# A change to a kernel

A Trainium2 kernel in Tile. Each change is traced through the code before it is run; then its result is given, and at the end why.

## The kernel

This version passes the check below.

~~~python
from contextlib import ExitStack, contextmanager
import concourse.bass as bass
import concourse.tile as tile
from concourse import mybir
from concourse.bass import ts
from concourse.masks import make_identity
from concourse._compat import with_exitstack
F32 = mybir.dt.float32
I32 = mybir.dt.int32
U32 = mybir.dt.uint32
AF = mybir.ActivationFunctionType
ALU = mybir.AluOpType
AX = mybir.AxisListType
P = 128
KW = 4
EPS = 1e-5
MASKED = -(2.0**117)
@with_exitstack
def gated_xattn_moe(
    ctx: ExitStack,
    tc: tile.TileContext,
    x: bass.AP,
    xT: bass.AP,
    kvT: bass.AP,
    seg: bass.AP,
    g_both: bass.AP,
    wqg: bass.AP,
    wkv: bass.AP,
    wo: bass.AP,
    wo_out: bass.AP,
    w1: bass.AP,
    b1: bass.AP,
    w2: bass.AP,
    b2: bass.AP,
    out: bass.AP,
    B: int,
    LKV: int,
):
    nc = tc.nc
    NTOK, D = x.shape
    E = b2.shape[0]
    F = b1.shape[1] * P
    NT = NTOK // P
    KD = D // P
    NF = F // P
    H, HD = 16, 16
    TPB = NT // B
    GMAX = 2
    sizes = [2, 2, 1, 1, 1, 1] + [2] * ((NT - 8) // 2)
    RAMP = 5
    GROUPS = [(sum(sizes[:i]), n) for i, n in enumerate(sizes)]
    EDGE = KW - 1
    LKW = LKV + 2 * EDGE
    TOPK = 2
    CAP = NTOK + P
    ROW = D + 2 * E
    NS = (NTOK * TOPK + E * (P - 1)) // P
    PE, SP = mybir.EngineType.PE, mybir.EngineType.SP
    SYNC = mybir.DependencyInfo(mybir.DependencyClass.Sync, mybir.DependencyReason.DATA)
    ORDER = mybir.DependencyInfo(mybir.DependencyClass.NoSync, mybir.DependencyReason.DATA)
    @contextmanager
    def in_order(*engines):
        traced = nc.cur_bb.bb.instructions
        old = {i.name for i in traced}
        yield
        for i in nc.cur_bb.bb.instructions:
            if i.name not in old and i.engine in (engines or (mybir.EngineType.DVE,)):
                if i.engine in order:
                    tc.add_manual_dep(i, order[i.engine].name, ORDER, reason="in this order")
                order[i.engine] = i
    order = {}
    def surely(tiles):
        return max(0, -((E * (P - 1) - TOPK * P * tiles) // P))
    NW = max(NS - surely(NT), surely(RAMP))
    const = ctx.enter_context(tc.tile_pool(name="const", bufs=1))
    dram = ctx.enter_context(tc.tile_pool(name="dram", bufs=1, space=bass.MemoryType.DRAM))
    near = [dram.tile([P + EDGE, 2 * D], F32, name=f"near{b}") for b in range(B)]
    every = dram.tile([B * LKW, 2 * D], F32, name="every")
    xs = dram.tile([E * CAP + P, ROW], F32, name="xs")
    xv = x.rearrange("(b p j) d -> b p j d", p=P, j=TPB)
    ov = out[0:NTOK].rearrange("(b p j) d -> b p j d", p=P, j=TPB)
    w2_sb = const.tile([P, E * NF, D], F32, name="w2_sb")
    early = w2_sb[:, (E - 2) * NF :, :].rearrange("p f d -> p (f d)")
    taken = [0]
    def early_tile(n, pattern, **sizes):
        taken[0] += n
        return early[:, taken[0] - n : taken[0]].rearrange(pattern, **sizes)
    DG = D + E
    seg_i = const.tile([P, NT], I32, name="seg_i")
    nc.sync.dma_start(out=seg_i, in_=seg)
    src0 = early_tile(KD * P, "p (k c) -> p k c", k=KD)
    nc.sync.dma_start(out=src0, in_=kvT[:, :, EDGE : EDGE + P])
    wkv_sb = early_tile(KD * 2 * D, "p (k d) -> p k d", k=KD)
    nc.scalar.dma_start(out=wkv_sb, in_=wkv)
    wqg_in = early_tile(KD * DG, "p (k d) -> p k d", k=KD)
    nc.scalar.dma_start(out=wqg_in, in_=wqg)
    xT_sb = const.tile([P, NT, KD, P], F32, name="xT_sb")
    x_sb = const.tile([P, NT, D], F32, name="x_sb")
    gates = const.tile([P, 2], F32, name="gates")
    nc.scalar.dma_start(out=gates, in_=g_both.partition_broadcast(P))
    wo_sb = const.tile([P, KD, DG], F32, name="wo_sb")
    wo_o = early_tile(KD * D, "p (k d) -> p k d", k=KD)
    src_rest = early_tile(KD * (B - 1) * P, "p (k b c) -> p k b c", k=KD, b=B - 1)
    def behind(i, *others, dep=ORDER):
        for other in others:
            tc.add_manual_dep(i, other.name, dep, reason="not in the way")
    def load_xT(b):
        return nc.sync.dma_start(out=xT_sb[:, ts(b, TPB)], in_=xT[:, ts(b, TPB)]).ins
    def load_x(b):
        return nc.sync.dma_start(out=x_sb[:, ts(b, TPB), :], in_=xv[b]).ins
    first_loads = [load_xT(0), load_x(0)]
    nc.scalar.dma_start(out=wo_o, in_=wo_out)
    nc.scalar.dma_start(out=wo_sb[:, :, 0:D], in_=wo)
    ident = const.tile([P, P], F32, name="ident")
    make_identity(nc, ident)
    all_one = const.tile([P, P], F32, name="all_one")
    nc.vector.memset(all_one, 1.0)
    upto = const.tile([P, P], F32, name="upto")
    nc.gpsimd.affine_select(
        out=upto,
        in_=all_one,
        pattern=[[1, P]],
        compare_op=ALU.is_gt,
        fill=0.0,
        base=0,
        channel_multiplier=-1,
    )
    lowere = const.tile([P, E, E], F32, name="lowere")
    nc.gpsimd.memset(lowere, 0.0)
    for e in range(E):
        nc.gpsimd.memset(lowere[:, e, 0 : e + 1], 1.0)
    def iota_f(name, shape, pattern, base=0, cm=0):
        t_i = const.tile(shape, I32, name=name + "_i")
        nc.gpsimd.iota(t_i, pattern=pattern, base=base, channel_multiplier=cm)
        t_f = const.tile(shape, F32, name=name)
        nc.gpsimd.tensor_copy(t_f, t_i)
        return t_f
    NJ = NTOK // P
    eid = iota_f("eid", [P, E], [[1, E]])
    ebase = iota_f("ebase", [P, E], [[CAP, E]])
    pbase = iota_f("pbase", [P, E], [[CAP, E]], cm=1)
    jfull = iota_f("jfull", [P, NJ], [[P, NJ]], base=P)
    jany = iota_f("jany", [P, NJ], [[P, NJ]], base=1)
    sid = iota_f("sid", [P, NS], [[1, NS]])
    srow = iota_f("srow", [P, NS], [[P, NS]])
    tokid = const.tile([P, NT + 1], I32, name="tokid")
    nc.gpsimd.iota(
        tokid[:, 0:NT].rearrange("p (b j) -> p b j", j=TPB),
        pattern=[[P * TPB, B], [1, TPB]],
        base=0,
        channel_multiplier=TPB,
    )
    nc.gpsimd.iota(tokid[:, NT : NT + 1], pattern=[[0, 1]], base=NTOK, channel_multiplier=1)
    padrow = const.tile([P, ROW], F32, name="padrow")
    nc.gpsimd.memset(padrow, 0.0)
    nc.gpsimd.tensor_copy(
        padrow[:, D:ROW].rearrange("p (e c) -> p e c", c=2)[:, :, 1].bitcast(I32),
        tokid[:, NT : NT + 1].to_broadcast([P, E]),
    )
    seg_f = const.tile([P, NT], F32, name="seg_f")
    nc.vector.tensor_copy(seg_f, seg_i)
    neg = const.tile([P, NT, KW], F32, name="neg")
    for o in range(KW):
        nc.vector.tensor_scalar(
            neg[:, :, KW - 1 - o], seg_f, float(o), MASKED, ALU.is_lt, ALU.mult
        )
    win = const.tile([P, NT], F32, name="win")
    nc.vector.tensor_scalar(win, seg_f, 0.0, float(LKV - 1 + EDGE), ALU.max, ALU.min)
    top = const.tile([P, 1], F32, name="top")
    nc.vector.tensor_reduce(top, win, AX.X, ALU.max)
    idx_near = const.tile([P, NT], I32, name="idx_near")
    nc.vector.tensor_scalar(idx_near, win, float(P - 1), None, ALU.min)
    idx_every = const.tile([P, NT], I32, name="idx_every")
    for b in range(B):
        nc.vector.tensor_scalar(
            idx_every[:, ts(b, TPB)], win[:, ts(b, TPB)], float(b * LKW), None, ALU.add
        )
    def project(kv, psum, src, n, table, first, name, after=None):
        pkv = psum.tile([P, 2 * D], F32, tag="m", name=f"pkv_{name}")
        for k in range(KD):
            nc.tensor.matmul(
                pkv[0:n], src[:, k, 0:n], wkv_sb[:, k, :], start=(k == 0), stop=(k == KD - 1)
            )
        i = nc.scalar.copy(kv[0:n], pkv[0:n]).ins
        if after is not None:
            behind(i, after)
        nc.sync.dma_start(out=table[first : first + n, :], in_=kv[0:n])
    def project_near(kv, psum, src, b, after=None):
        project(kv, psum, src, P, near[b], EDGE, f"near{b}", after)
        queue = nc.scalar if b == 0 else nc.sync
        return queue.dma_start(
            out=near[b][0:EDGE, :].unsqueeze(0),
            in_=kv[0:1, :].unsqueeze(1).to_broadcast([1, EDGE, 2 * D]),
        ).ins
    def gather(out, table, rows, idx):
        return nc.gpsimd.indirect_dma_start(
            out=out.rearrange("p o d -> p (o d)"),
            out_offset=None,
            in_=bass.AP(
                tensor=table.tensor,
                offset=table.offset,
                ap=[[2 * D, rows], [1, 2 * D]],
            ),
            in_offset=bass.IndirectOffsetOnAxis(ap=idx, axis=0),
        ).ins
    def gather_near(out, t):
        return gather(out, near[t // TPB], P + EDGE, idx_near[:, t : t + 1])
    def moments(mv, x, name):
        st = stat.tile([P, 6], F32, tag="st", name=f"st_{name}")
        nc.vector.bn_stats(st, x)
        nc.vector.bn_aggr(mv, st)
    mhalf = const.tile([P, max(GMAX, TPB)], F32, name="mhalf")
    nc.gpsimd.memset(mhalf, -0.5)
    def rsqrt(rs, mv, n, name, times=1.0, after=()):
        v = stat.tile([P, n], F32, tag=f"v{n}", name=f"v_{name}")
        i = nc.gpsimd.tensor_scalar(v, mv[:, :, 1], times, times * EPS, ALU.mult, ALU.add).ins
        behind(i, *after)
        return nc.gpsimd.tensor_tensor(rs, v, mhalf[:, 0:n], ALU.pow).ins
    rsa = const.tile([P, NT], F32, name="rsa")
    def normalise_first(b, after=()):
        mv = stat.tile([P, TPB, 2], F32, tag="mva", name=f"mva_{b}")
        for j in range(TPB):
            moments(mv[:, j, :], x_sb[:, b * TPB + j, :], f"a{b}_{j}")
        rsqrt(rsa[:, ts(b, TPB)], mv, TPB, f"a{b}", times=float(HD), after=after)
    stat = ctx.enter_context(tc.tile_pool(name="stat", bufs=3))
    far = const.tile([1, 1], I32, name="far")
    kv_first = early_tile(2 * D, "p (o d) -> p o d", o=1)[:, 0, :]
    wqg_sb = const.tile([P, KD, DG], F32, name="wqg_sb")
    tg = const.tile([P, 2], F32, name="tg")
    with tc.tile_pool(
        name="ps_t", bufs=1, space=bass.MemoryType.PSUM
    ) as ps_t:
        with in_order(PE, mybir.EngineType.DVE):
            ptop = ps_t.tile([1, P], F32, tag="ptop", name="ptop")
            seen_top = nc.tensor.transpose(ptop, top, ident).ins
            for load in first_loads:
                behind(load, seen_top, dep=SYNC)
            far_f = const.tile([1, 1], F32, name="far_f")
            nc.vector.tensor_reduce(far_f, ptop, AX.X, ALU.max)
            nc.vector.tensor_copy(far, far_f)
            stored = project_near(kv_first, ps_t, src0, 0)
            pg = ps_t.tile([P, DG], F32, tag="pg", name="pg")
            for k in range(KD):
                nc.tensor.matmul(pg, all_one, wqg_in[:, k, :], start=(k == 0), stop=(k == KD - 1))
            nc.vector.scalar_tensor_tensor(
                wqg_sb,
                pg.unsqueeze(1).to_broadcast([P, KD, DG]),
                -1.0 / D,
                wqg_in,
                ALU.mult,
                ALU.add,
            )
        nc.scalar.activation(tg, gates, AF.Tanh)
        pwg = ps_t.tile([P, KD, E], F32, tag="pwg", name="pwg")
        for m in range(KD):
            for k in range(KD):
                i = nc.tensor.matmul(
                    pwg[:, m, :],
                    wo_o[:, k, ts(m, P)],
                    wqg_sb[:, k, D:DG],
                    start=(k == 0),
                    stop=(k == KD - 1),
                ).ins
        nc.scalar.activation(wo_sb[:, :, D:DG], pwg, AF.Copy, scale=tg[:, 0:1])
    behind(load_x(1), stored)
    for b in range(1, B):
        nc.sync.dma_start(
            out=src_rest[:, :, b - 1, :], in_=kvT[:, :, b * LKW + EDGE : b * LKW + EDGE + P]
        )
    far_v = nc.values_load(
        far,
        min_val=0,
        max_val=LKV - 1 + EDGE,
        skip_runtime_bounds_check_because="clipped above",
    )
    def project_all():
        with tc.tile_pool(name="tab", bufs=2) as tab, tc.tile_pool(
            name="ps_t", bufs=2, space=bass.MemoryType.PSUM
        ) as ps_t:
            for b in range(B):
                for r in range(0, LKW, P):
                    n = min(P, LKW - r)
                    first = b * LKW + r
                    src = tab.tile([P, KD, P], F32, tag="src", name=f"src_{first}")
                    nc.sync.dma_start(out=src[:, :, 0:n], in_=kvT[:, :, first : first + n])
                    kv = tab.tile([P, 2 * D], F32, tag="kv", name=f"kv_{first}")
                    project(kv, ps_t, src, n, every, first, f"all{first}")
    def layers(is_near):
        order.clear()
        with ExitStack() as inner:
            _layers(inner, is_near)
    def _layers(ctx, is_near):
        def pool(name, bufs, psum=False):
            space = {"space": bass.MemoryType.PSUM} if psum else {}
            return ctx.enter_context(tc.tile_pool(name=name, bufs=bufs, **space))
        keep = pool("keep", 1)
        gat = pool("gat", 3)
        att = pool("att", 2)
        small = pool("small", 3)
        gate = pool("gate", 2)
        ffn = pool("ffn", 3)
        ps_m = pool("ps_m", 2, True)
        ps_q = pool("ps_q", 2, True)
        ps_x = pool("ps_x", 1, True)
        ps_h = pool("ps_h", 2, True)
        ps_y = pool("ps_y", 1, True)
        run = keep.tile([P, NT + 1, E], F32, name="run")
        nc.vector.memset(run[:, 0, :], 0.0)
        scatters, reads = [], []
        def scatter(rows, where):
            i = nc.gpsimd.indirect_dma_start(
                out=xs,
                out_offset=bass.IndirectOffsetOnAxis(ap=where, axis=0),
                in_=rows,
                in_offset=None,
            ).ins
            for other in scatters + reads:
                tc.declare_no_dep(i, other, reason="rows of their own")
            scatters.append(i)
        def reads_rows(i, done):
            for other in scatters[:done]:
                tc.add_manual_dep(i, other.name, SYNC, reason="rows of any scatter so far")
            for other in scatters[done:]:
                tc.declare_no_dep(i, other, reason="rows of their own")
            reads.append(i)
        gathered, ops, asked, seen, exps, mvs, logits = {}, {}, {}, {}, {}, {}, {}
        group_of = {t: (g, t - t0) for g, (t0, n) in enumerate(GROUPS) for t in range(t0, t0 + n)}
        def rows_of(t):
            gt = gat.tile([P, KW, 2 * D], F32, tag="g", name=f"g_{t}")
            if is_near:
                i = gather_near(gt, t)
            else:
                i = gather(gt, every, B * LKW, idx_every[:, t : t + 1])
            gathered[t] = gt
            return i
        def stage_ask(t):
            pq = ps_q.tile([P, DG], F32, tag="q", name=f"pq_{t}")
            for k in range(KD):
                nc.tensor.matmul(
                    pq, xT_sb[:, t, k, :], wqg_sb[:, k, :], start=(k == 0), stop=(k == KD - 1)
                )
            asked[t] = small.tile([P, E], F32, tag="asked", name=f"asked_{t}")
            nc.scalar.copy(asked[t], pq[:, D:DG])
            ops[t] = pq
        def stage_attend(t):
            pq = ops.pop(t)
            gt = gathered.pop(t)
            prod = att.tile([P, KW, D], F32, tag="prod", name=f"prod_{t}", bufs=3)
            sc = small.tile([P, KW, H], F32, tag="sc", name=f"sc_{t}")
            seen[t] = nc.vector.tensor_tensor(
                prod, pq[:, 0:D].unsqueeze(1).to_broadcast([P, KW, D]), gt[:, :, 0:D], ALU.mult
            ).ins
            nc.vector.tensor_reduce(
                sc.rearrange("p o h -> p (o h)"),
                prod.rearrange("p o (h d) -> p (o h) d", d=HD),
                AX.X,
                ALU.add,
            )
            yield
            nc.vector.tensor_tensor(
                sc, sc, neg[:, t, :].unsqueeze(2).to_broadcast([P, KW, H]), ALU.add
            )
            mx = small.tile([P, H], F32, tag="mx", name=f"mx_{t}")
            nc.vector.tensor_reduce(mx, sc.rearrange("p o h -> p h o"), AX.X, ALU.max)
            nc.vector.tensor_tensor(
                sc, sc, mx.unsqueeze(1).to_broadcast([P, KW, H]), ALU.subtract
            )
            ex = small.tile([P, KW, H], F32, tag="ex", name=f"ex_{t}")
            exps[t] = nc.scalar.activation(ex, sc, AF.Exp, scale=rsa[:, t : t + 1]).ins
            yield
            sm = small.tile([P, H], F32, tag="sm", name=f"sm_{t}")
            nc.vector.tensor_reduce(sm, ex.rearrange("p o h -> p h o"), AX.X, ALU.add)
            rc = small.tile([P, H], F32, tag="rc", name=f"rc_{t}")
            nc.vector.reciprocal(rc, sm)
            pr = small.tile([P, KW, H], F32, tag="pr", name=f"pr_{t}")
            nc.vector.tensor_tensor(
                pr, ex, rc.unsqueeze(1).to_broadcast([P, KW, H]), ALU.mult
            )
            yield
            v = att.tile([P, KW, D], F32, tag="prod", name=f"v_{t}", bufs=3)
            nc.vector.tensor_tensor(
                v.rearrange("p o (h d) -> p o h d", d=HD),
                gt[:, :, D : 2 * D].rearrange("p o (h d) -> p o h d", d=HD),
                pr.unsqueeze(3).to_broadcast([P, KW, H, HD]),
                ALU.mult,
            )
            if t + 1 < RAMP:
                ops[t] = v
                yield
                return
            nc.vector.tensor_add(v[:, 0:2, :], v[:, 0:2, :], v[:, 2:4, :])
            ao = att.tile([P, 1, D], F32, tag="ao", name=f"ao_{t}")
            nc.vector.tensor_add(ao[:, 0, :], v[:, 0, :], v[:, 1, :])
            ops[t] = ao
            yield
        def stage_out(t):
            ao = ops.pop(t)
            pa = ps_m.tile([P, KD, P], F32, tag="m", name=f"pa_{t}")
            parts = ao.shape[1]
            traced = len(nc.cur_bb.bb.instructions)
            for k in range(KD):
                for o in range(parts):
                    if parts == 1:
                        nc.tensor.transpose(pa[:, k, :], ao[:, o, ts(k, P)], ident)
                    else:
                        nc.tensor.matmul(
                            pa[:, k, :],
                            ao[:, o, ts(k, P)],
                            ident,
                            start=(o == 0),
                            stop=(o == parts - 1),
                        )
            if RAMP <= t and t + 1 in seen:
                for i in nc.cur_bb.bb.instructions[traced:]:
                    if i.engine == PE:
                        behind(i, seen[t + 1])
            aoT = att.tile([P, KD, P], F32, tag="aoT", name=f"aoT_{t}")
            nc.scalar.copy(aoT, pa)
            po = ps_m.tile([P, DG], F32, tag="m", name=f"po_{t}")
            for k in range(KD):
                nc.tensor.matmul(
                    po, aoT[:, k, :], wo_sb[:, k, :], start=(k == 0), stop=(k == KD - 1)
                )
            nc.vector.scalar_tensor_tensor(
                x_sb[:, t, :], po[:, 0:D], tg[:, 0:1], x_sb[:, t, :], ALU.mult, ALU.add
            )
            g, j = group_of[t]
            if j == 0:
                mvs[g] = stat.tile([P, GMAX, 2], F32, tag="mv", name=f"mv_{g}")
                logits[g] = gate.tile([P, GMAX, E], F32, tag="lg", name=f"lg_{g}")
            nc.vector.tensor_tensor(logits[g][:, j, :], po[:, D:DG], asked.pop(t), ALU.add)
            moments(mvs[g][:, j, :], x_sb[:, t, :], f"b{t}")
        def stage_route(g):
            t0, GT = GROUPS[g]
            tiles = slice(t0, t0 + GT)
            for b in range(t0 // TPB, (t0 + GT - 1) // TPB + 1):
                c0, c1 = max(t0, b * TPB), min(t0 + GT, (b + 1) * TPB)
                stores.append(
                    nc.sync.dma_start(
                        out=ov[b, :, c0 - b * TPB : c1 - b * TPB, :], in_=x_sb[:, c0:c1, :]
                    ).ins
                )
            row = gate.tile([P, GMAX, ROW], F32, tag="rows", name=f"rows_{g}", bufs=3)[:, 0:GT]
            row_meta = row[:, :, D:ROW].rearrange("p t (e c) -> p t e c", c=2)
            best = gate.tile([P, GMAX, E], F32, tag="best", name=f"best_{g}")[:, 0:GT]
            which = gate.tile([P, GMAX, E], U32, tag="which", name=f"which_{g}")[:, 0:GT]
            lg = logits.pop(g)[:, 0:GT]
            for j in range(GT):
                nc.vector.max(best[:, j, :], lg[:, j, :])
                nc.vector.max_index(which[:, j, :], best[:, j, :], lg[:, j, :])
            ex = gate.tile([P, GMAX, E], F32, tag="exg", name=f"exg_{g}")[:, 0:GT]
            nc.vector.tensor_tensor(
                ex, lg, best[:, :, 0:1].to_broadcast([P, GT, E]), ALU.subtract
            )
            hot = gate.tile([P, GMAX, TOPK, E], F32, tag="hot", name=f"hot_{g}")[:, 0:GT]
            nc.vector.tensor_tensor(
                hot,
                which[:, :, 0:TOPK].unsqueeze(3).to_broadcast([P, GT, TOPK, E]),
                eid.unsqueeze(1).unsqueeze(1).to_broadcast([P, GT, TOPK, E]),
                ALU.is_equal,
            )
            pick = gate.tile([P, GMAX, E], F32, tag="pick", name=f"pick_{g}")[:, 0:GT]
            nc.vector.tensor_add(pick, hot[:, :, 0, :], hot[:, :, 1, :])
            for j in range(GT):
                t = t0 + j
                nc.vector.tensor_add(run[:, t + 1, :], run[:, t, :], pick[:, j, :])
            pp = ps_m.tile([P, GT * E], F32, tag="m", name=f"pp_{g}")
            nc.tensor.matmul(
                pp, upto, pick.rearrange("p t e -> p (t e)"), start=True, stop=False
            )
            nc.tensor.matmul(
                pp,
                all_one,
                run[:, tiles, :].rearrange("p t e -> p (t e)"),
                start=False,
                stop=True,
            )
            mv = mvs.pop(g)[:, 0:GT, :]
            rs = stat.tile([P, GMAX], F32, tag="rs", name=f"rs_{g}")[:, 0:GT]
            nm = stat.tile([P, GMAX], F32, tag="nm", name=f"nm_{g}")[:, 0:GT]
            root = rsqrt(rs, mv, GT, f"b{g}")
            if t0 == RAMP - 1:
                for i in scatters[-TOPK * GROUPS[g - 1][1] // 2 :]:
                    behind(i, root)
            named = nc.gpsimd.tensor_copy(
                row_meta[:, :, :, 1].bitcast(I32),
                tokid[:, tiles].unsqueeze(2).to_broadcast([P, GT, E]),
            ).ins
            behind(named, root)
            for j in range(GT):
                nc.scalar.activation(ex[:, j, :], ex[:, j, :], AF.Exp, scale=rs[:, j : j + 1])
            yield
            place = gate.tile([P, GMAX, E], F32, tag="place", name=f"place_{g}")[:, 0:GT]
            nc.vector.tensor_tensor(
                place,
                pp.rearrange("p (t e) -> p t e", e=E),
                ebase.unsqueeze(1).to_broadcast([P, GT, E]),
                ALU.add,
            )
            nc.vector.tensor_tensor(
                hot, hot, place.unsqueeze(2).to_broadcast([P, GT, TOPK, E]), ALU.mult
            )
            pos = gate.tile([P, GMAX, TOPK], I32, tag="pos", name=f"pos_{g}")[:, 0:GT]
            with nc.allow_low_precision("row numbers"):
                nc.vector.tensor_reduce(pos, hot, AX.X, ALU.add)
            nc.vector.scalar_tensor_tensor(nm, mv[:, :, 0], -1.0, rs, ALU.mult, ALU.mult)
            rows_in = [
                nc.scalar.activation(
                    row[:, j, 0:D],
                    x_sb[:, t0 + j, :],
                    AF.Identity,
                    bias=nm[:, j : j + 1],
                    scale=rs[:, j : j + 1],
                ).ins
                for j in range(GT)
            ]
            gs = gate.tile([P, GMAX], F32, tag="gs", name=f"gs_{g}")[:, 0:GT]
            nc.vector.tensor_reduce(gs, ex, AX.X, ALU.add)
            nc.vector.reciprocal(gs, gs)
            yield
            weighted = nc.vector.scalar_tensor_tensor(
                row_meta[:, :, :, 0],
                ex,
                tg[:, 1:2],
                gs.unsqueeze(2).to_broadcast([P, GT, E]),
                ALU.mult,
                ALU.mult,
            ).ins
            for i in rows_in:
                tc.declare_no_dep(weighted, i, reason="other columns")
            for j in range(GT):
                for c in range(TOPK):
                    scatter(row[:, j, :], pos[:, j, c : c + 1])
            yield
        ready = []
        done = []
        stores = []
        issued = keep.tile([P, E], F32, name="issued")
        nc.gpsimd.memset(issued, 0.0)
        nextrow = keep.tile([P, E], F32, name="nextrow")
        nc.gpsimd.tensor_copy(nextrow, ebase)
        past = keep.tile([P, NW, E + 2], F32, name="past")
        nc.gpsimd.memset(past[:, :, 0], 1.0)
        nc.gpsimd.tensor_copy(past[:, :, E + 1], srow[:, 0:NW])
        step = keep.tile([P, E + 2], F32, name="step")
        nc.gpsimd.memset(step, 1.0)
        base = keep.tile([P, E + 2], F32, name="base")
        nc.gpsimd.memset(base, 0.0)
        nc.gpsimd.memset(base[:, E + 1 : E + 2], float(E * CAP))
        took = keep.tile([P, E + 1], F32, name="took")
        nc.gpsimd.memset(took, 0.0)
        def queue(tiles, w, last=False):
            q = len(ready)
            J = min(w, NJ)
            pn = ps_m.tile([P, E], F32, tag="m", name=f"pn_{q}")
            nc.tensor.matmul(pn, all_one, run[:, tiles, :], start=True, stop=True)
            left = gate.tile([P, E], F32, tag="left", name=f"left_{q}")
            nc.vector.tensor_tensor(left, pn, issued, ALU.subtract)
            over = gate.tile([P, E, J], F32, tag="over", name=f"over_{q}")
            nc.vector.tensor_tensor(
                over,
                left.unsqueeze(2).to_broadcast([P, E, J]),
                (jany if last else jfull)[:, 0:J].unsqueeze(1).to_broadcast([P, E, J]),
                ALU.is_ge,
            )
            new = gate.tile([P, E], F32, tag="new", name=f"new_{q}")
            nc.vector.tensor_reduce(new, over, AX.X, ALU.add)
            upb = gate.tile([P, E, E], F32, tag="upb", name=f"upb_{q}")
            nc.vector.tensor_tensor(
                upb, lowere, new.unsqueeze(1).to_broadcast([P, E, E]), ALU.mult
            )
            ends = gate.tile([P, E], F32, tag="ends", name=f"ends_{q}")
            nc.vector.tensor_reduce(ends, upb, AX.X, ALU.add)
            nc.vector.tensor_tensor(
                past[:, 0:w, 1 : E + 1],
                ends.unsqueeze(1).to_broadcast([P, w, E]),
                sid[:, 0:w].unsqueeze(2).to_broadcast([P, w, E]),
                ALU.is_le,
            )
            expert = gate.tile([P, w], I32, tag="expert", name=f"expert_{q}", bufs=4)
            row = gate.tile([P, w], I32, tag="row", name=f"row_{q}", bufs=4)
            with nc.allow_low_precision("small integers"):
                nc.vector.tensor_reduce(expert, past[:, 0:w, 1:E], AX.X, ALU.add)
            first = gate.tile([P, E], F32, tag="first", name=f"first_{q}")
            nc.vector.tensor_tensor(first, ends, new, ALU.subtract)
            nc.vector.scalar_tensor_tensor(
                base[:, 1 : E + 1], first, -float(P), nextrow, ALU.mult, ALU.add
            )
            nc.vector.tensor_tensor(
                step[:, 0 : E + 1], base[:, 1 : E + 2], base[:, 0 : E + 1], ALU.subtract
            )
            val = gate.tile([P, w, E + 2], F32, tag="val", name=f"val_{q}")
            nc.vector.tensor_tensor(
                val,
                past[:, 0:w, :],
                step.unsqueeze(1).to_broadcast([P, w, E + 2]),
                ALU.mult,
            )
            with nc.allow_low_precision("row numbers"):
                nc.vector.tensor_reduce(row, val, AX.X, ALU.add)
            if last:
                nc.vector.tensor_scalar(
                    row, row, float(E * CAP), None, ALU.min
                )
                pad_f = gate.tile([P, E], F32, tag="pad_f", name="pad_f")
                nc.vector.tensor_add(pad_f, pn, pbase)
                pad = gate.tile([P, E], I32, tag="pad", name="pad")
                nc.vector.tensor_copy(pad, pad_f)
                for e in range(E):
                    scatter(padrow, pad[:, e : e + 1])
            else:
                nc.vector.tensor_scalar(took[:, 1 : E + 1], ends, float(w), None, ALU.min)
                take = gate.tile([P, E], F32, tag="take", name=f"take_{q}")
                nc.vector.tensor_tensor(take, took[:, 1 : E + 1], took[:, 0:E], ALU.subtract)
                nc.vector.scalar_tensor_tensor(
                    issued, take, float(P), issued, ALU.mult, ALU.add
                )
                nc.vector.scalar_tensor_tensor(
                    nextrow, take, float(P), nextrow, ALU.mult, ALU.add
                )
            for i in range(w):
                ready.append((len(ready), q, expert[0:1, i : i + 1], row[0:1, i : i + 1]))
                done.append((len(scatters), len(stores)))
        why = "entries name experts and rows of their regions"
        def fetch_weights(s, queued, expert, row):
            be_v = nc.values_load(
                expert,
                engines=[SP],
                min_val=0,
                max_val=E - 1,
                skip_runtime_bounds_check_because=why,
            )
            w1s = ffn.tile([P, KD, F], F32, tag="w1s", name=f"w1s_{s}")
            nc.sync.dma_start(
                out=w1s.rearrange("p k f -> p (k f)"), in_=w1[bass.ds(be_v * P, P), :]
            )
            b1s = ffn.tile([P, NF], F32, tag="b1s", name=f"b1s_{s}", bufs=5)
            nc.sync.dma_start(out=b1s, in_=b1[bass.ds(be_v * P, P), :])
            b2s = ffn.tile([P, D], F32, tag="b2s", name=f"b2s_{s}", bufs=5)
            nc.sync.dma_start(out=b2s, in_=b2[bass.ds(be_v, 1), :].to_broadcast([P, D]))
            return be_v, w1s, b1s, b2s
        def fetch_rows(s, queued, expert, row, be_v):
            br_v = nc.values_load(
                row,
                engines=[SP],
                min_val=0,
                max_val=E * CAP,
                skip_runtime_bounds_check_because=why,
            )
            xg = ffn.tile([P, D], F32, tag="xg", name=f"xg_{s}")
            reads_rows(nc.sync.dma_start(out=xg, in_=xs[bass.ds(br_v, P), 0:D]).ins, done[s][0])
            ms = ffn.tile([P, 2], F32, tag="ms", name=f"ms_{s}", bufs=6)
            reads_rows(
                nc.sync.dma_start(
                    out=ms, in_=xs[bass.ds(br_v, P), bass.ds(be_v * 2 + D, 2)]
                ).ins,
                done[s][0],
            )
            return xg, ms
        def turn(s, xg):
            px = ps_x.tile([P, KD, P], F32, tag="x", name=f"pxg_{s}")
            for k in range(KD):
                nc.tensor.transpose(px[:, k, :], xg[:, ts(k, P)], ident)
            xgT = ffn.tile([P, KD, P], F32, tag="xgT", name=f"xgT_{s}")
            with tc.high_priority():
                copy = nc.vector.tensor_copy(xgT, px).ins
            return xgT, copy
        def up(s, xgT, w1s, b1s):
            hT = ffn.tile([P, NF, P], F32, tag="hT", name=f"hT_{s}", bufs=2)
            HF = NF // 2
            for half in range(2):
                ph = ps_h.tile([P, HF, P], F32, tag="h", name=f"ph_{s}_{half}")
                for i in range(HF):
                    f = half * HF + i
                    for k in range(KD):
                        m = nc.tensor.matmul(
                            ph[:, i, :],
                            w1s[:, k, ts(f, P)],
                            xgT[:, k, :],
                            start=(k == 0),
                            stop=(k == KD - 1),
                        ).ins
                        if half == 1 and i == 0 and k == 0:
                            middle = m
                for i in range(HF):
                    f = half * HF + i
                    with tc.high_priority():
                        nc.scalar.activation(
                            hT[:, f, :], ph[:, i, :], AF.Silu, bias=b1s[:, f : f + 1]
                        )
            return hT, middle
        def down(s, hT, ms, b2s, queued, expert, row):
            be_v = nc.values_load(
                expert,
                engines=[PE],
                min_val=0,
                max_val=E - 1,
                skip_runtime_bounds_check_because=why,
            )
            py = ps_y.tile([P, D], F32, tag="y", name=f"py_{s}")
            for f in range(NF):
                m = nc.tensor.matmul(
                    py,
                    hT[:, f, :],
                    w2_sb[:, bass.ds(be_v * NF + f, 1), :].rearrange("p o d -> p (o d)"),
                    start=(f == 0),
                    stop=(f == NF - 1),
                ).ins
                if f == NF // 2:
                    middle = m
            yw = ffn.tile([P, D], F32, tag="yw", name=f"yw_{s}", bufs=3)
            with tc.high_priority():
                outs[s] = nc.vector.scalar_tensor_tensor(
                    yw, py, ms[:, 0:1], b2s, ALU.mult, ALU.add
                ).ins
            acc = nc.gpsimd.indirect_dma_start(
                out=out,
                out_offset=bass.IndirectOffsetOnAxis(ap=ms[:, 1:2].bitcast(I32), axis=0),
                in_=yw,
                in_offset=None,
                compute_op=ALU.add,
            ).ins
            for other in stores[done[s][1] :]:
                tc.declare_no_dep(acc, other, reason="tokens of later tiles")
            adds[s] = acc
            return middle
        weights, rows, turned, pending, outs, adds = {}, {}, {}, [], {}, {}
        def fetch(s):
            if s < NS and s not in rows:
                weights[s] = fetch_weights(*ready[s])
                rows[s] = fetch_rows(*ready[s], weights[s][0])
        def block(s):
            fetch(s)
            fetch(s + 1)
            if s not in turned:
                turned[s], _ = turn(s, rows[s][0])
            _, w1s, b1s, b2s = weights[s]
            xg, ms = rows[s]
            hT, half = up(s, turned.pop(s), w1s, b1s)
            nc.scalar.activation(b2s, b2s, AF.Copy, scale=ms[:, 0:1])
            if s - 2 in outs:
                behind(outs[s - 2], half)
                if s < surely(NT - 2):
                    behind(adds[s - 2], half)
            if s + 1 < NS:
                turned[s + 1], copy = turn(s + 1, rows[s + 1][0])
            middle = finish()
            if s + 1 < NS and middle is not None:
                behind(copy, middle)
            pending.append((s, hT, ms, b2s) + ready[s][1:])
        def finish():
            if pending:
                return down(*pending.pop())
        AHEAD = 2
        if is_near:
            kv_near = ffn.tile([P, B, 2 * D], F32, tag="w1s", name="kv_near")
        gathers = [rows_of(t) for t in range(AHEAD)]
        with in_order():
            normalise_first(0, after=gathers)
        stage_ask(0)
        nc.sync.dma_start(out=xs[E * CAP : E * CAP + P, :], in_=padrow)
        ends = {first + n: g for g, (first, n) in enumerate(GROUPS)}
        before = 0
        for i in range(NT + 1):
            if i + AHEAD < NT:
                gathers.append(rows_of(i + AHEAD))
            attend = stage_attend(i) if i < NT else iter(())
            queued = surely(i) if i in ends else 0
            with in_order():
                next(attend, None)
                if i != RAMP:
                    next(attend, None)
                if i < RAMP:
                    for _ in attend:
                        pass
                if i:
                    stage_out(i - 1)
                if i + 1 < NT:
                    stage_ask(i + 1)
                if i in ends:
                    for _ in stage_route(ends[i]):
                        pass
                if i >= RAMP and queued:
                    queue(i, queued - before)
                    before = queued
                if i == NT:
                    queue(i, NS - before, last=True)
                if i in (0, RAMP, RAMP + 2):
                    normalise_first(1 + (i + 1) // TPB)
                for _ in attend:
                    pass
            if is_near and i == 0:
                for b in range(1, B):
                    project_near(
                        kv_near[:, b, :], ps_m, src_rest[:, :, b - 1, :], b, after=exps[0]
                    )
            if i < E // 2:
                loads = [load_xT(i + 1), load_x(i + 2)] if i + 2 < B else []
                if i + 2 == B:
                    loads.append(load_xT(i + 1))
                for e in (2 * i, 2 * i + 1):
                    loads.append(nc.sync.dma_start(out=w2_sb[:, ts(e, NF), :], in_=w2[ts(e, P), :]).ins)
                for load in loads:
                    behind(load, seen[i], dep=SYNC)
        s = 0
        while s < NS:
            block(s)
            s += 1
        finish()
    with tc.If(far_v < P, preferred_fallthrough_block=True) as cmp:
        layers(True)
    with cmp.Else():
        project_all()
        layers(False)
_INS = ["x", "xT", "kvT", "seg", "g_both", "wqg", "wkv", "wo", "wo_out", "w1", "b1", "w2", "b2"]
def kernel(
    x,
    ctx_1024,
    itok_BxS_0_511,
    g_xattn,
    g_ffn,
    L0_xattn_Wq,
    L0_xattn_Wkv,
    L0_xattn_Wo,
    L0_ffn_gate_w,
    L0_ffn_w1,
    L0_ffn_b1,
    L0_ffn_w2,
    L0_ffn_b2,
):
    import numpy as np
    import concourse.bacc as bacc
    from concourse.bass_utils import run_bass_kernel_spmd
    x = np.asarray(x)
    kv_src = np.asarray(ctx_1024)
    B, S, D = x.shape
    LKV = kv_src.shape[1]
    def by_input(w):
        w = np.asarray(w)
        return w.T.reshape(-1, P, w.shape[0]).transpose(1, 0, 2)
    b1 = np.asarray(L0_ffn_b1)
    E = b1.shape[0]
    def by_row(w):
        w = np.asarray(w)
        return w.reshape(E, -1, P, w.shape[2]).transpose(0, 2, 1, 3).reshape(E * P, -1)
    kv_src = np.pad(kv_src, ((0, 0), (KW - 1, KW - 1), (0, 0)), mode="edge")
    data = {
        "x": x.reshape(B * S, D),
        "kvT": kv_src.reshape(B * kv_src.shape[1], -1, P).transpose(2, 1, 0),
        "seg": np.asarray(itok_BxS_0_511).reshape(B, P, -1).transpose(1, 0, 2).reshape(P, -1),
        "xT": x.reshape(B, P, -1, D // P, P).transpose(4, 0, 2, 3, 1).reshape(P, -1, D // P, P),
        "g_both": np.concatenate([np.asarray(g_xattn), np.asarray(g_ffn)]),
        "wqg": np.concatenate([by_input(L0_xattn_Wq), by_input(L0_ffn_gate_w)], axis=2),
        "wkv": by_input(L0_xattn_Wkv),
        "wo": by_input(L0_xattn_Wo),
        "wo_out": np.asarray(L0_xattn_Wo).reshape(-1, P, D).transpose(1, 0, 2),
        "w1": by_row(L0_ffn_w1),
        "b1": b1.reshape(E, -1, P).transpose(0, 2, 1).reshape(E * P, -1),
        "w2": by_row(L0_ffn_w2),
        "b2": np.asarray(L0_ffn_b2),
    }
    nc = bacc.Bacc("TRN2", target_bir_lowering=False, num_devices=1)
    arrays, args = {}, []
    for name in _INS:
        a = np.ascontiguousarray(data[name])
        arrays[f"in_{name}"] = a
        args.append(
            nc.dram_tensor(f"in_{name}", a.shape, mybir.dt.from_np(a.dtype), kind="ExternalInput").ap()
        )
    args.append(nc.dram_tensor("out", (B * S + P, D), F32, kind="ExternalOutput").ap())
    with tile.TileContext(nc) as tc:
        gated_xattn_moe(tc, *args, B, LKV)
    r = run_bass_kernel_spmd(nc, [arrays], core_ids=[0])
    return r.results[0]["out"][: B * S].reshape(B, S, D)
~~~

## The check

Each version is built for the chip and then run in the instruction-level simulator with its race detector on. The run must end, and the outputs must be finite and agree with the reference within bounds. A version can fail by a data race, a semaphore race, a deadlock, NaN or inf, wrong values, a read of memory that it has not written, or a refusal by the build. The simulator fills memory that was never written with NaN and refuses most reads of bytes that still belong to an earlier tile. Tile gives a tile its slot at its first write; tiles of one tag take their slots in the order in which the code first writes them, while other ready work may be reordered; a deadlock over slots is found when the kernel is built.

## Change 1, to the kernel above

~~~diff
--- before.py
+++ after.py
@@ -55,6 +55,7 @@
     CAP = NTOK + P
     ROW = D + 2 * E
     NS = (NTOK * TOPK + E * (P - 1)) // P
+    MOST = NS - 2
     PE, SP = mybir.EngineType.PE, mybir.EngineType.SP
     SYNC = mybir.DependencyInfo(mybir.DependencyClass.Sync, mybir.DependencyReason.DATA)
     ORDER = mybir.DependencyInfo(mybir.DependencyClass.NoSync, mybir.DependencyReason.DATA)
@@ -547,6 +548,7 @@
         base = keep.tile([P, E + 2], F32, name="base")
         nc.gpsimd.memset(base, 0.0)
         nc.gpsimd.memset(base[:, E + 1 : E + 2], float(E * CAP))
+        behind_sure = keep.tile([1, 1], I32, name="behind_sure")
         took = keep.tile([P, E + 1], F32, name="took")
         nc.gpsimd.memset(took, 0.0)
         def queue(tiles, w, last=False):
@@ -599,6 +601,7 @@
             with nc.allow_low_precision("row numbers"):
                 nc.vector.tensor_reduce(row, val, AX.X, ALU.add)
             if last:
+                nc.vector.tensor_copy(behind_sure, ends[0:1, E - 1 : E])
                 nc.vector.tensor_scalar(
                     row, row, float(E * CAP), None, ALU.min
                 )
@@ -726,7 +729,7 @@
             return middle
         weights, rows, turned, pending, outs, adds = {}, {}, {}, [], {}, {}
         def fetch(s):
-            if s < NS and s not in rows:
+            if s < limit[0] and s not in rows:
                 weights[s] = fetch_weights(*ready[s])
                 rows[s] = fetch_rows(*ready[s], weights[s][0])
         def block(s):
@@ -742,16 +745,17 @@
                 behind(outs[s - 2], half)
                 if s < surely(NT - 2):
                     behind(adds[s - 2], half)
-            if s + 1 < NS:
+            if s + 1 < limit[0]:
                 turned[s + 1], copy = turn(s + 1, rows[s + 1][0])
             middle = finish()
-            if s + 1 < NS and middle is not None:
+            if s + 1 < limit[0] and middle is not None:
                 behind(copy, middle)
             pending.append((s, hT, ms, b2s) + ready[s][1:])
         def finish():
             if pending:
                 return down(*pending.pop())
         AHEAD = 2
+        limit = [MOST]
         if is_near:
             kv_near = ffn.tile([P, B, 2 * D], F32, tag="w1s", name="kv_near")
         gathers = [rows_of(t) for t in range(AHEAD)]
@@ -802,11 +806,21 @@
                     loads.append(nc.sync.dma_start(out=w2_sb[:, ts(e, NF), :], in_=w2[ts(e, P), :]).ins)
                 for load in loads:
                     behind(load, seen[i], dep=SYNC)
-        s = 0
-        while s < NS:
+        for s in range(MOST):
             block(s)
-            s += 1
         finish()
+        n_v = nc.values_load(
+            behind_sure,
+            min_val=0,
+            max_val=NS - surely(NT),
+            skip_runtime_bounds_check_because="a queue's blocks",
+        )
+        with tc.If(n_v > MOST - surely(NT)):
+            limit[0] = NS
+            order.clear()
+            for s in range(MOST, NS):
+                block(s)
+            finish()
     with tc.If(far_v < P, preferred_fallthrough_block=True) as cmp:
         layers(True)
     with cmp.Else():
~~~

### Trace

1. The hunks, in order.
- `MOST = NS - 2`: a Python constant.
- `behind_sure`: a new [1, 1] I32 SBUF tile in pool `keep` (bufs 1).
- In `queue(last=True)`: a VectorE copy of `ends[0:1, E-1:E]` (F32) into `behind_sure` (I32).
- `fetch`: bound `NS` becomes `limit[0]`; touches tags `w1s`, `b1s`, `b2s`, `xg`, `ms`.
- `block`: `turn(s + 1)` and its `behind` edge are bounded by `limit[0]`; tags `x` (PSUM) and `xgT`.
- `limit = [MOST]`.
- The block loop runs to `MOST` and calls `finish()`. A `values_load` of `behind_sure` follows, then a `tc.If` nested inside the outer `If`/`Else`, holding blocks `MOST` and `NS-1` and a second `finish()`.

2. Sizes. The input shapes are not printed; they are inferred from the code. `nc.vector.max(best[:, j, :], ...)` into E columns points to E = 8. `H, HD = 16, 16` gives D = 256. `normalise_first(1 + (i + 1) // TPB)` at i = 0, 5, 7 gives b = 1, 2, 3 with TPB = 4, so B = 4, NT = 16 and NTOK = 2048. Then NS = (4096 + 1016) // 128 = 39 and MOST = 37. `surely(16)` = -((1016 - 4096) // 128) = -(-25) = 25. NW = max(14, surely(5) = 3) = 14.

3. What `before` holds at the last queue. At i = NT, `ends` contains 16, so `queued = surely(16) = 25`. `queue(16, queued - before)` runs and sets `before = 25`. Then `queue(16, 39 - 25 = 14, last=True)` runs. `ready` has 39 entries, and entries 25 to 38 come from the last queue.

4. Is the condition right? In the last queue, `new[e]` counts the blocks of `left = pn - issued` against `jany` (1, 129, ...), which is the ceiling of left/128, capped at J = 14. `ends[E-1]` is the sum over all experts, since `lowere[:, E-1, :]` is all ones.
- With 4096 routed rows over 8 experts, the full blocks number at least (4096 - 1016)/128 rounded up, which is 25. All 25 earlier entries are therefore real blocks.
- The remainder is 4096 - 3200 = 896 rows, so `ends[E-1]` lies between 7 and 14. This fits `max_val = NS - surely(NT) = 14`.
- Entry i of the last queue is real when i < `ends[E-1]`. Global s = 37 is i = 12 and s = 38 is i = 13.
- The test is `n_v > 37 - 25 = 12`. At n_v = 12 the last real entry is i = 11, s = 36, inside the first loop. At n_v = 13, s = 37 is needed and the branch is taken.

Skipped entries have every `past` bit set and are clipped to row `E * CAP`, the pad rows with weight 0 and token ids NTOK + p. Those ids fall outside `out[: B * S]`. The arithmetic holds on both sides of the boundary.

5. The new copy. The name `ends` inside `queue` is the local gate tile, assigned there, and not the dictionary of `_layers`. It is written by `tensor_reduce(ends, upb, ...)` earlier in the same call. The operands are SBUF to SBUF on partition 0, F32 to I32 on VectorE, the same form as `tensor_copy(far, far_f)`, and it is not a reduction, so `allow_low_precision` is not involved. Its VectorE neighbours are the `row` reduce and the `row` clip, chained by `in_order`. `behind_sure` is written once per branch, before the `values_load`, which is a tracked read of a tile. Each of `layers(True)` and `layers(False)` has its own `keep` and its own write.

6. The end of the first loop.
- `block(35)`: `fetch(36)` passes 36 < 37, and `turn(36)` runs.
- `block(36)`: `fetch(37)` is refused and no turn runs. `finish()` runs `down(35)`. The short circuit `s + 1 < limit[0]` keeps the unassigned `copy` from being read. Block 36 is appended to `pending`.
- The outer `finish()` runs `down(36)`.

`turned` and `pending` are now empty. No `w1s`, `xg`, `xgT`, `hT`, `ms` or PSUM tile is left with a reader inside the branch, so no slot is held across the boundary waiting for code that may be skipped.

7. Inside the branch, `block(37)`.
- `fetch(37)` and `fetch(38)` take two of the 3 slots of `w1s` and `xg`.
- `turn(37)` runs because 37 is not in `turned`.
- `outs[35]` exists, so `behind(outs[35], half)` is traced.
- `37 < surely(14)`: surely(14) = -((1016 - 3584) // 128) = 21, so the `adds` edge is not added.
- `finish()` finds `pending` empty and returns None.

In `block(38)`, `behind(outs[36], half)` is traced, `down(37)` runs, and the last `finish()` runs `down(38)`.

8. The suspicion: do these two edges ask for an impossible order? `behind(i, other)` calls `tc.add_manual_dep(i, other.name, ORDER)`, which puts `i` after `other`. Here `i` is the VectorE `yw` instruction of `down(35)` or `down(36)`, traced before the `If`, and `half` is a matmul inside it. An `If` block is scheduled as a discrete unit, and this one is traced after the code in front of it, so the edge points backward across the block boundary.
- The edge is NoSync: it is a scheduling order and produces no semaphore wait, so it cannot hang at run time if the branch is skipped.
- Within the outer block a cycle would need the `If` to depend on `outs[35]`. It does, through the `yw`, `ms` and `py` tags.
- Whether the builder drops an edge to an instruction of another block, refuses it, or counts it as a cycle is decided in lines not printed, and the Trainium skill does not say.

9. Forward edges across the boundary. `reads_rows` adds SYNC edges from the `xs` reads in the branch to `scatters[:done]`. For s = 37 and 38, `done` was recorded after the pad scatters, so it covers all of them. These point from later code to earlier code, in the direction the block order already gives. The passing kernel has cross-block edges of this direction: `behind(load, ...)` is within one block, so that is no example. `scatters[done:]` and `stores[done[s][1]:]` are empty slices, so no `declare_no_dep` crosses the boundary.

10. The accumulating DMAs into `out`. The Trainium skill, in DMA: Bandwidth & Descriptors, states that an accumulate overlapping another access of the same bytes loses a write unless the earlier DMA's semaphore is awaited. No line declares `acc` independent of an earlier `acc`, so `adds[37]` stays behind `adds[36]` through the tracked write to `out`. The tiles `expert` and `row` of the last queue (bufs 4) are read inside the branch, and no later tile of those tags overwrites them. `order.clear()` has no effect on `block`, which never uses `in_order`.

11. Weighing. Values, slots and reads close on printed lines in steps 4 to 7. The one open point is the pair of backward NoSync edges of step 8, which could end in a build refusal or a reported cycle but carries no wait, and it rests on builder behaviour that is not printed. The riskiest new access is the branch's read of the `xs` rows for blocks 37 and 38, closed by `tc.add_manual_dep(i, other.name, SYNC, ...)` in `reads_rows`. The forecast is a pass, with a build refusal or deadlock over step 8 as the main alternative.

Verdict before the run: it passes the check (chance of passing: 66 in 100).

### Result

The version deadlocked.

~~~text
DeadlockException: Deadlock detected!
Tile py_36_4237 (needed by I-4238, InstMatmult from kernel.py::705) is waiting for a slot of tag 'y' of pool 'ps_y' (bufs=1); all of that tag's slots are held by py_35_4220.
If the tiles on a line above must be live at the same time, raise bufs= for their tag or give some of them another tag.
  line 885, in kernel: with tile.TileContext(nc) as tc:
~~~

## Trying a fix

Step 8 found it: `behind(outs[s - 2], half)` in block 37 puts `outs[35]`, the reader of py_35, after a matmul inside the `If`. py_36 precedes the `If` and needs the one slot of tag 'y'. Block 38 does likewise with `outs[36]`; clearing `outs` inside the branch drops both edges.

~~~diff
--- before.py
+++ after.py
@@ -819,4 +819,5 @@
             limit[0] = NS
             order.clear()
+            outs.clear()
             for s in range(MOST, NS):
                 block(s)
~~~

With `outs` empty, blocks 37 and 38 find no s - 2 entry, so `outs[35]` can run and release py_35 before py_36 is written. `outs` serves only NoSync edges; the data dependencies stay tracked. `down(37)` adds `outs[37]`, which no later block asks for. Tiles and slots are unchanged. The remaining risk is a hidden fault of the nested `If` or its register load, which the early build stop could not show. Chance of passing: 83 in 100.

The patched version passed the check.

The run confirms that dropping both edges lets the build finish and the check pass; it was not run on a chip. `outs.clear()` cures the fault for the check. It gives up only the order of `outs[35]` and `outs[36]` behind the two matmuls in the branch, while the shortened loop and the conditional blocks stay. The condition `if s - 2 in outs:` in `block` is another place to mend.

## Why change 1 failed

A NoSync edge holds no data, but the scheduler must still keep it. An instruction that frees a slot may therefore not be put behind one inside an `If` when code inside that `If`, or code in front of it that the `If` depends on, needs the slot. The rule follows from an `If` being scheduled as one unit; in this kernel the `If` depends on `outs[35]`, and `ps_y` has bufs=1.

Before the change both ends of each edge lay in one block, and `up(s)` is traced before `down(s - 1)` and needs no 'y' slot.

On a chip. The build stops while the instructions are being ordered, so no program exists and nothing reaches a chip.

The trace in hindsight. Step 8 found the edge and left it open. It stated that a cycle "would need the `If` to depend on `outs[35]`. It does", then left the builder's answer to "lines not printed". Its point that the edge "produces no semaphore wait, so it cannot hang at run time" answers a run-time hang only, not the order at build. Its mention of the `ms` tag is wrong: with bufs=6, `ms_37` and `ms_38` do not need the slot of `ms_35`. Step 11 repeated "carries no wait" and ranked a cycle present on every build below a pass.

Step 6 is false in saying that "no slot is held across the boundary waiting for code that may be skipped": the edge keeps `py_35` live until a matmul inside the branch. Step 11's claim that slots "close on printed lines" repeats this error. Step 9's "The passing kernel has cross-block edges of this direction" is unsupported by its own example. The counts of steps 2 to 4 stand, and the patched version passed with them unchanged.

To carry over. When the last trips of a loop move into a `tc.If`, list every manual edge traced in those trips that puts an earlier instruction behind one inside the block, NoSync edges included. If that earlier instruction releases a slot that is needed by code inside the block, or by code before it that the block depends on, the build deadlocks.
